# A change to a kernel

A Trainium2 kernel in raw Bass. Each change is traced through the code before it is run; then its result is given, and at the end why.

## The inputs

From the reference program:

~~~python
kernel_name = 'mk_conv_seq_d1_conv_nchw256_r4_8aa79f'
~~~

The reference program's inputs, by name, type and shape:

~~~text
x: float32 [16, 64, 16, 16]
L0_conv_norm1_g: float32 [64]
L0_conv_norm1_b: float32 [64]
L0_conv_in_w: float32 [192, 64]
L0_conv_in_b: float32 [192]
L0_conv_out_w: float32 [64, 64]
L0_conv_out_b: float32 [64]
L0_conv_proj_w: float32 [64, 64]
L0_conv_proj_b: float32 [64]
L0_conv_norm2_g: float32 [64]
L0_conv_norm2_b: float32 [64]
L0_conv_fc1_w: float32 [256, 64]
L0_conv_fc1_b: float32 [256]
L0_conv_fc2_w: float32 [64, 256]
L0_conv_fc2_b: float32 [64]
~~~

## The kernel

This version passes the check below. Parts that the changes do not touch are left out, as marked.

~~~python
from contextlib import ExitStack
import numpy as np
import concourse.bass as bass
from concourse import mybir
F32 = mybir.dt.float32
BF16 = mybir.dt.bfloat16
ALU = mybir.AluOpType
ACT = mybir.ActivationFunctionType
AX = mybir.AxisListType
B, C, HH, WW = 16, 64, 16, 16
WIN, SHIFT = 8, 4
HEADS = 8
D = C // HEADS
HIDDEN = 4 * C
EPS = 1e-6
P = 128
TOK = HH * WW
TILES = B // 2
L = WIN * WIN
BLK = TOK // P
GRP = BLK * 2
SLOTS = 4
RG = SLOTS * D
M2 = HIDDEN // P
STEP = 2 * TOK
STEPS = TILES // 2
ALL = TILES * TOK
QB = 4
VB = 5
AHEAD = 3
NV = 10
B1, BQK, QS, BV, OUTB, PROJB, B2, FC2B, FC1B = 0, 1, 2, 3, 4, 5, 6, 7, 8
E_VEC = 0
E_SEL = E_VEC + NV
E_SPREAD = E_SEL + 6
E_ONES = E_SPREAD + 24
E_SLOT = E_ONES + 32
E_ROW = E_SLOT + SLOTS
E_G1 = E_ROW + 2
E_IN = E_G1 + 2
EARLY = E_IN + 3 * C
LATE = HIDDEN + M2 * C + 2 * P + C
def swin_block_kernel(nc, x_tok_d, x_ch_d, early_d, ident_d, late_d, out_d):
    ctx = ExitStack()
    with ctx:
        def sb(name, shape, dtype=F32):
            return ctx.enter_context(nc.sbuf_tensor(name, shape, dtype))
        def bank(name, n=1):
            return ctx.enter_context(nc.psum_tensor(name, [P, n, 512], F32))
        def sem(name):
            return ctx.enter_context(nc.semaphore(name))
        x_tok = sb("x_tok", [P, ALL])
        x_ch = sb("x_ch", [P, ALL])
        early = sb("early", [P, EARLY])
        ident_sb = sb("ident_sb", [P, P])
        ident = ident_sb[:]
        late = sb("late", [P, LATE])
        vec = early[:, E_VEC:E_VEC + NV]
        sel6 = early[:, E_SEL:E_SEL + 6]
        spread8 = early[:, E_SPREAD:E_SPREAD + 8]
        spread16 = early[:, E_SPREAD + 8:E_SPREAD + 24]
        ones2 = early[:, E_ONES:E_ONES + 32]
        slot_mask = early[:, E_SLOT:E_SLOT + SLOTS]
        row_mask = early[:, E_ROW:E_ROW + 2]
        g1 = early[:, E_G1:E_G1 + 1]
# ... lines 66 to 88 left out
        minus_half = sb("minus_half", [P, GRP])
        xhat = sb("xhat", [P, 2, TOK])
        xn = sb("xn", [P, 2, TOK])
# ... lines 92 to 101 left out
        attn = sb("attn", [P, TOK])
        y_both = sb("y_both", [P, 2, ALL])
        y_all = y_both[:, 0, :]
        y_sq = y_both[:, 1, :]
        y_part = sb("y_part", [P, TOK])
        y_mean = sb("y_mean", [P, L])
        y_msq = sb("y_msq", [P, L])
        y_var_row = sb("y_var_row", [P, L])
        y_var = sb("y_var", [P, BLK, 32])
        rstd2 = sb("rstd2", [P, BLK, 2])
        rstd2_x = sb("rstd2_x", [P, 2, BLK, P])
        z_all = sb("z_all", [P, ALL])
        hidden = sb("hidden", [P, 2, M2, 2, STEP])
        result = sb("result", [P, 2, STEP])
        ps_s = bank("ps_s", 2)
        ps_t = bank("ps_t", 2)
        ps_m = bank("ps_m", 2)
        ps_u = bank("ps_u")
        ps_o = bank("ps_o")
        early_loaded = sem("early_loaded")
        ident_loaded = sem("ident_loaded")
        late_loaded = sem("late_loaded")
        xch_loaded = sem("xch_loaded")
        zeros_set = sem("zeros_set")
        half_set = sem("half_set")
        mean_w_set = sem("mean_w_set")
        masked_zeroed = [sem(f"masked_zeroed{i}") for i in range(QB)]
        vz_zeroed = sem("vz_zeroed")
# ... lines 130 to 151 left out
        xn_copied = sem("xn_copied")
        qk_projected = sem("qk_projected")
        v_projected = sem("v_projected")
        qk_first_copied = sem("qk_first_copied")
        qk_copied = sem("qk_copied")
        v_copied = sem("v_copied")
# ... lines 158 to 168 left out
        probs_done = sem("probs_done")
# ... lines 170 to 175 left out
        y_part_done = sem("y_part_done")
        y_done = sem("y_done")
        y_squared = sem("y_squared")
        y_summed = sem("y_summed")
        y_mean_done = sem("y_mean_done")
        y_var_row_done = sem("y_var_row_done")
        y_msq_done = sem("y_msq_done")
        y_var_done = sem("y_var_done")
        y_rstd_done = sem("y_rstd_done")
        y_rstd_wide = sem("y_rstd_wide")
        y_rstd_spread = sem("y_rstd_spread")
        z_done = sem("z_done")
        fc1_done = sem("fc1_done")
        gelu_done = sem("gelu_done")
        fc2_done = sem("fc2_done")
        result_done = sem("result_done")
        xtok_loaded = [sem(f"xtok_loaded{i}") for i in range(4)]
        stored = [sem(f"stored{s}") for s in range(STEPS)]
        XTOK = [(0, 1), (1, 2), (2, 4), (4, 8)]
        def bf16_high(ap):
            return ap.bitcast(BF16).rearrange("q (i b) -> q i b", b=2)[:, :, 1]
        def xtok_load(k):
            return next(i for i, (a, b) in enumerate(XTOK) if a <= k < b)
        def tile_ok(k):
            return 0 <= k < TILES
        def tokens(k):
            return slice(k * TOK, (k + 1) * TOK)
        def score_bank(k, w):
            return ps_t if k == 0 and w == 1 else ps_s
        def scores_t_bank(k, w):
            return ps_m if k >= TILES - 3 and w == 1 else ps_t
        SPLIT = (TILES - 5, TILES - 4)
        def store_parts(s):
            return [(0, STEP // 2), (STEP // 2, STEP)] if s == STEPS - 1 else [(0, STEP)]
        def spread_bank(k):
            if k < TILES - 4:
                return ps_m[:, 1, :]
            return (ps_u[:, 0, 0:], ps_u[:, 0, TOK:], ps_o[:, 0, 0:], ps_o[:, 0, TOK:])[k - TILES + 4]
        def fc1_bank(s, m):
            return (ps_s, ps_t, ps_m)[(2 * s + m) % 3]
        def fc2_bank(s, a=0):
            return ps_o if s == 2 else ps_m if a else ps_u
        block = ctx.enter_context(nc.Block())
        @block.sync
        def _(sp):
            def mask_heads(k, dst, src, done, heads=SLOTS):
                b = k % QB
# ... lines 223 to 242 left out
        def _(pe):
            def warm_up(products, ps=ps_t):
                for _ in range(products):
                    nc.tensor.matmul(ps[:, 0, 0:P], zeros[:], zeros[:], start=True, stop=True)
            def x_transpose(k):
                if k == 0:
                    pe.wait_ge(x_first_scaled, 1)
                    pe.wait_ge(ident_loaded, 16)
                else:
                    pe.wait_ge(x_scaled, k)
                if k >= 1:
                    pe.wait_ge(v_copied, 2 * k)
                for n in range(BLK):
                    ins = nc.tensor.transpose(ps_m[:, 0, n * P:(n + 1) * P],
                                              xhat[:, k % 2, n * P:(n + 1) * P], ident)
                ins.then_inc(x_transposed, 1)
            def project_qk(k):
                pe.wait_ge(xn_copied, k + 1)
                if k >= 2 * AHEAD + 1:
                    pe.wait_ge(z_done, k - 2 * AHEAD)
                for w in range(2):
                    r = slice(C * w, C * w + C)
                    for s in range(2):
                        ins = nc.tensor.matmul(ps_m[C * s:C * s + C, w, 0:TOK], w_qkv[r, C * s:C * s + C],
                                               xn[r, k % 2, :], start=True, stop=True, tile_position=(C * w, C * s))
                ins.then_inc(qk_projected, 1)
            def project_v(k):
                if k == 0:
                    pe.wait_ge(qk_copied, 1)
# ... lines 272 to 280 left out
            def project_qkv(k):
                project_qk(k)
                project_v(k)
# ... lines 284 to 301 left out
            def scores_t_ready(k, w):
                if w == 0:
                    pe.wait_ge(q_masked[k % QB], 64 * (k // QB) + (64 if k % QB else 32))
                if k == 0:
                    pe.wait_ge(q_masked_act, w + 1)
                if k + w == 0:
                    pe.wait_ge(max_found, 2)
                if k + w >= 1 and scores_t_bank(k, w) is ps_t:
                    pe.wait_ge(probs_done, 2 * k + w - (k > TILES - 3))
                if scores_t_bank(k, w) is ps_m:
                    pe.wait_ge(z_done, k - 3)
                    if k == TILES - 3:
                        pe.wait_ge(v_copied, 2 * TILES)
                    else:
                        pe.wait_ge(probs_done, 2 * k)
            def scores(k, w):
                scores_ready(k, w)
                for n in range(BLK):
                    for g in range(2):
                        for u in range(2):
                            ins = score_unit(score_bank(k, w), 0, qk, k, w, n, g, u)
                ins.then_inc(scores_done, 1)
# ... lines 324 to 335 left out
            def scores_t(j, w):
                scores_t_ready(j, w)
                for n in range(BLK):
                    for g in range(2):
                        for u in range(2):
                            score_unit(scores_t_bank(j, w), C, qk, j, w, n, g, u)
            def shift_scores(k, w):
                pe.wait_ge(max_spread, 2 * k + w + 1)
                if k + w == 0:
                    pe.wait_ge(minus_sel_made, 1)
                for e in range(2 if k == 0 else 1):
                    for g in range(2):
                        for u in range(2):
                            r = L * (u ^ g)
                            t = scores_t_bank(k, w)[L * u:L * u + L, g, :]
                            if k == 0:
                                ins = nc.tensor.matmul(t.rearrange("q (c e i) -> q c e i", c=8, e=2)[:, :, e, :],
                                                       minus_sel[r:r + L, 2 * e + g, :],
                                                       max_x[r:r + L, 0, w, 0:TOK].rearrange("q (c i) -> q c i", c=8),
                                                       start=False, stop=True, skip_group_check=True, tile_position=(r, L * u))
                            else:
                                ins = nc.tensor.matmul(t, minus_sel[r:r + L, 4 + g, :], max_x[r:r + L, k % 2, w, :],
                                                       start=False, stop=True, skip_group_check=True, tile_position=(r, L * u))
                ins.then_inc(scores_shifted, 1)
            def weigh_values(k, w):
                pe.wait_ge(probs_done, 2 * k + w + 1)
                if w == 0:
                    pe.wait_ge(v_copied, 2 * k + 2)
                    if k >= 1:
                        pe.wait_ge(sums_transposed, k)
                    if k in (0, VB - 1):
                        pe.wait_ge(vz_set, 4 if k else 2)
                u5 = ps_u[:, 0, :].rearrange("q (w n e g i) -> q w n e g i", w=2, n=BLK, e=2, g=2)
                for g in range(2):
                    for n in range(BLK):
                        for h in range(SLOTS):
                            c = ((g * BLK + n) * SLOTS + h) * L
                            ins = nc.tensor.matmul(u5[32 * h:32 * h + 32, w, n, :, g, :],
                                                   vz[:, k % VB, w, n, SLOTS * g + h, :], probs[:, w, c:c + L],
                                                   start=True, stop=True, tile_position=(0, 32 * h))
                ins.then_inc(values_weighed, 1)
            def project_out(k):
                pe.wait_ge(attn_done, k + 1)
                if k == 0:
                    pe.wait_ge(late_weights_made, 6)
                    pe.wait_ge(w_fc1_made, 1)
                if k >= 1:
                    pe.wait_ge(y_var_row_done, k)
                for j in range(4):
                    u, c = j // 2, 32 * (j % 2)
                    ins = nc.tensor.matmul(ps_o[32 * j:32 * j + 32, 0, 0:TOK], w_out[:, u, c:c + 32], attn[:],
                                           start=True, stop=True, tile_position=(0, 32 * j))
                ins.then_inc(out_projected, 1)
            def y_sum(k):
                pe.wait_ge(y_done, k + 1)
                pe.wait_ge(y_squared, k + 1)
                for j in range(4):
                    c = k * TOK + L * j
                    ins = nc.tensor.matmul(ps_o[32 * j:32 * j + 32, 0, 0:2 * L], ones2, y_both[:, :, c:c + L],
                                           start=True, stop=True, tile_position=(0, 32 * j))
                ins.then_inc(y_summed, 1)
            def y_spread(k):
                pe.wait_ge(y_rstd_wide, k + 1)
                if k < 2:
                    pe.wait_ge(v_copied, 2 * (k + 2 * AHEAD + 1))
                    if k == 1:
                        pe.wait_ge(z_done, 1)
                elif k < TILES - 4:
                    pe.wait_ge(probs_done, 2 * (k + 4))
                elif k == TILES - 4:
                    pe.wait_ge(sums_transposed, TILES)
                elif k == TILES - 2:
                    pe.wait_ge(y_var_done, TILES)
                for n in range(BLK):
                    ins = nc.tensor.transpose(spread_bank(k)[:, n * P:(n + 1) * P], rstd2_x[:, k % 2, n, :], ident)
                ins.then_inc(y_rstd_spread, 1)
            def fc1(s, m):
                i = 2 * s + m
                pe.wait_ge(z_done, 2 * s + 2)
                if i == 0:
                    pe.wait_ge(w_fc1_made, 1)
                if i in (1, 2):
                    pe.wait_ge(probs_done, 2 * TILES - 2 + i)
                if i >= 3:
                    pe.wait_ge(gelu_done, i - 2)
                for w in range(2):
                    r = slice(C * w, C * w + C)
                    ins = nc.tensor.matmul(fc1_bank(s, m)[:, w, :], w_fc1[r, m * P:(m + 1) * P],
                                           z_all[r, s * STEP:(s + 1) * STEP],
                                           start=True, stop=True, tile_position=(C * w, 0))
                ins.then_inc(fc1_done, 1)
            def fc2(s):
                pe.wait_ge(gelu_done, 2 * s + 2)
                if s == 0:
                    pe.wait_ge(z_done, TILES - 2)
                if s == 1:
                    pe.wait_ge(result_done, 1)
# ... lines 433 to 448 left out
            def late_products_bias():
                for m in range(M2):
                    nc.tensor.matmul(ps_o[:, 0, C + 1 + m:C + 2 + m], w_fc1_t[0:C, m * P:(m + 1) * P],
                                     vec[0:C, B2:B2 + 1], start=True, stop=True)
                nc.tensor.matmul(ps_o[:, 0, C + 3:C + 4], w_v_x, vec[0:C, B1:B1 + 1],
                                 start=True, stop=True).then_inc(late_products_done, 1)
            def fc1_mean():
                pe.wait_ge(w_fc1_scaled, 1)
                pe.wait_ge(late_weights_made, 5)
                nc.tensor.matmul(ps_o[:, 0, TOK:2 * TOK], mean_w[:], w_fc1_s[:],
                                 start=True, stop=True).then_inc(w_fc1_mean_done, 1)
            def bias_of_v():
                pe.wait_ge(late_weights_made, 5)
                for w in range(2):
                    ins = nc.tensor.matmul(ps_o[C * w:C * w + C, 0, C + 4:C + 5], w_out[:, 0, :], b_v[:],
                                           start=True, stop=True)
                ins.then_inc(late_products_done, 1)
# ... lines 466 to 476 left out
                late_products_bias()
            def slot(t):
                more = tile_ok(t + 1)
                if more:
                    scores_both(t + 1, 0, t, 0)
                else:
                    scores_t(t, 0)
                if t == 1:
                    x_transpose(AHEAD + 1)
                if t >= TILES - 2:
                    y_spread(t - AHEAD - 1)
                shift_scores(t, 0)
                if t == 1:
                    weigh_values(0, 1)
                if tile_ok(t + AHEAD):
                    project_qkv(t + AHEAD)
                if t >= 2:
                    weigh_values(t - 1, 1)
                    project_out(t - 2)
                if more:
                    scores_both(t + 1, 1, t, 1)
                else:
                    scores_t(t, 1)
                shift_scores(t, 1)
                if t == 1:
                    fc1_mean()
                    bias_of_v()
                if tile_ok(t + AHEAD + 1):
                    x_transpose(t + AHEAD + 1)
                if AHEAD <= t < TILES - 3:
                    y_spread(t - AHEAD)
                weigh_values(t, 0)
                if t >= 2:
                    y_sum(t - 2)
            pe.wait_ge(zeros_set, 1)
            warm_up(8)
            pe.wait_ge(early_loaded, 16)
            nc.tensor.matmul(ps_o[:, 0, 0:1], w_in_t[0:C, 0:2 * C], vec[0:C, B1:B1 + 1],
                             start=True, stop=True).then_inc(bias_product_done, 1)
            warm_up(3)
            pe.wait_ge(mean_w_set, 1)
            pe.wait_ge(w_in_scaled, 1)
            nc.tensor.matmul(ps_u[:, 0, 0:3 * C], mean_w[:], w_scaled[:],
                             start=True, stop=True).then_inc(w_in_mean_done, 1)
            warm_up(1)
            x_transpose(0)
# ... lines 523 to 531 left out
            project_qkv(1)
            warm_up(2, ps_u)
            first_slot()
            for t in range(1, TILES):
                slot(t)
            fc1(0, 0)
            fc1(0, 1)
            weigh_values(TILES - 1, 1)
            project_out(TILES - 2)
            fc1(1, 0)
            y_spread(TILES - 4)
            y_spread(TILES - 3)
            y_sum(TILES - 2)
            fc1(1, 1)
            project_out(TILES - 1)
            fc1(2, 0)
            y_sum(TILES - 1)
            fc2(0)
            fc1(2, 1)
            y_spread(TILES - 2)
            y_spread(TILES - 1)
            fc2(1)
# ... lines 554 to 558 left out
        def _(dve):
            def groups(ap):
                return ap.rearrange("q (n c) -> q n c", n=GRP)
            def ln1_stats(k):
                b = k % 2
                dve.wait_ge(xtok_loaded[xtok_load(k)], 16)
                if k >= 3:
                    dve.wait_ge(x_var_done, k - 2)
                for n in range(GRP):
                    c = k * TOK + n * C
                    nc.vector.bn_stats(stats1[:, b, n, :], x_tok[:, c:c + C]).then_inc(x_stats_done, 1)
                dve.wait_ge(x_stats_done, GRP * k + GRP)
                for n in range(GRP):
                    ins = nc.vector.bn_aggr(mv1[:, b, n, :], stats1[:, b, n, :])
                ins.then_inc(x_moments_done, 1)
            def ln1_var_first():
                dve.wait_ge(x_moments_done, 1)
                nc.vector.tensor_scalar(var1[:, 0, :], mv1[:, 0, :, 1], EPS, None, op0=ALU.add).then_inc(x_first_var_done, 1)
            def ln1_scale_first():
                dve.wait_ge(x_rstd_done, 1)
                nc.vector.tensor_tensor(groups(xhat[:, 0, :]), groups(x_tok[:, tokens(0)]),
                                        rstd1[:, 0, :].unsqueeze(2).to_broadcast([P, GRP, C]),
                                        op=ALU.mult).then_inc(x_first_scaled, 1)
            def find_max(k, w):
                dve.wait_ge(scores_done, 2 * k + w + 1)
                if k >= 1:
                    dve.wait_ge(max_transposed, 2 * k + w - 1)
                nc.vector.tensor_reduce(row_max[:, w, 0:16],
                                        score_bank(k, w)[:].rearrange("q g (h j) -> q (g h) j", j=L),
                                        axis=AX.X, op=ALU.max).then_inc(max_found, 1)
            def split_max(k, w):
                dve.wait_ge(max_found, 2 * k + w + 1)
                nc.vector.tensor_tensor(row_max[:, w, 16:32], row_max[:, w, 0:16], bf16_high(row_max[:, w, 0:16]),
                                        op=ALU.subtract).then_inc(max_split, 1)
            def transpose_max(k, w):
                dve.wait_ge(max_split, 2 * k + w + 1)
                if k >= 1:
                    dve.wait_ge(max_spread, 2 * k + w - 1)
                nc.vector.transpose(max_t[:, w, :], row_max[:, w, :]).then_inc(max_transposed, 1)
            def transpose_sums(k):
                dve.wait_ge(values_weighed, 2 * k + 2)
                if k >= 1:
                    dve.wait_ge(attn_scaled, k)
                nc.vector.transpose(sums[:].rearrange("q n r -> q (n r)"), ps_u[:, 0, :]).then_inc(sums_transposed, 1)
            def invert_sums(k):
                dve.wait_ge(sums_transposed, k + 1)
                nc.vector.reciprocal(recip[:], sums[:, :, 2 * D:2 * D + 2]).then_inc(recip_done, 1)
            def scale_attn(k):
                dve.wait_ge(recip_done, k + 1)
                if k >= 1:
                    dve.wait_ge(attn_done, k)
                nc.vector.tensor_tensor(attn_tok[:].rearrange("q n (u d) -> q n u d", u=2),
                                        sums[:, :, 0:2 * D].rearrange("q n (u d) -> q n u d", u=2),
                                        recip[:].unsqueeze(3).to_broadcast([P, 16, 2, D]),
                                        op=ALU.mult).then_inc(attn_scaled, 1)
            def transpose_attn(k):
                dve.wait_ge(attn_scaled, k + 1)
                if k >= 1:
                    dve.wait_ge(out_projected, k)
                nc.vector.transpose(attn[:], attn_tok[:].rearrange("q n e -> q (n e)")).then_inc(attn_done, 1)
            def residual(k):
                dve.wait_ge(out_projected, k + 1)
                if k == 0:
                    dve.wait_ge(xch_loaded, 16)
                    dve.wait_ge(late_weights_made, 6)
                nc.vector.scalar_tensor_tensor(y_all[:, tokens(k)], ps_o[:, 0, 0:TOK], b_out[:, 0:1], x_ch[:, tokens(k)],
                                               op0=ALU.add, op1=ALU.add).then_inc(y_done, 1)
            def ln2_var(k):
                if k >= TILES - 2:
                    dve.wait_ge(y_summed, k + 1)
                    dve.wait_ge(y_var_row_done, k)
                    nc.vector.tensor_copy(y_mean[:], ps_o[:, 0, 0:L]).then_inc(y_mean_done, 1)
                    dve.wait_ge(y_mean_done, k - TILES + 3)
                    nc.vector.tensor_tensor(y_msq[:], y_mean[:], y_mean[:], op=ALU.mult).then_inc(y_msq_done, 1)
                dve.wait_ge(y_msq_done, k + 1)
                if k >= 1:
                    dve.wait_ge(y_var_done, k)
                nc.vector.scalar_tensor_tensor(y_var_row[:], ps_o[:, 0, L:2 * L], EPS, y_msq[:],
                                               op0=ALU.add, op1=ALU.subtract).then_inc(y_var_row_done, 1)
                dve.wait_ge(y_var_row_done, k + 1)
                if k >= 1:
                    dve.wait_ge(y_rstd_done, k)
                nc.vector.transpose(y_var[:].rearrange("q b r -> q (b r)"), y_var_row[:]).then_inc(y_var_done, 1)
            def ln2_scale(k):
                dve.wait_ge(y_rstd_spread, k + 2 if k in (TILES - 4, TILES - 2) else k + 1)
                nc.vector.tensor_tensor(z_all[:, tokens(k)].rearrange("q (j b i) -> q j b i", j=4, b=BLK),
                                        y_all[:, tokens(k)].rearrange("q (j b i) -> q j b i", j=4, b=BLK),
                                        spread_bank(k)[:, 0:TOK].rearrange("q (b j i) -> q j b i", j=4, b=BLK),
                                        op=ALU.mult).then_inc(z_done, 1)
            def mask_k_first(w):
                if w == 0:
                    dve.wait_ge(qk_first_copied, 1)
                else:
                    dve.wait_ge(qk_copied, 1)
                for h in range(3):
                    ins = nc.vector.tensor_scalar(masked[0:C, 0, h, w], qk[C:P, 0, w], slot_mask[C:P, h:h + 1], None,
                                                  op0=ALU.mult)
                ins.then_inc(k_masked_dve, 1)
            def late_weights():
                dve.wait_ge(late_products_done, 1)
                for u in range(2):
                    nc.vector.tensor_scalar(w_out[:, u, :], ps_o[:, 0, 0:C], row_mask[:, u:u + 1], None,
                                            op0=ALU.mult).then_inc(late_weights_made, 1)
                nc.vector.tensor_tensor(b_fc1[:], ps_o[:, 0, C + 1:C + 1 + M2], vec[:, FC1B:FC1B + M2],
                                        op=ALU.add).then_inc(late_weights_made, 1)
# ... lines 664 to 667 left out
            def late_bias():
                dve.wait_ge(late_weights_made, 5)
                dve.wait_ge(late_products_done, 2)
                nc.vector.tensor_tensor(b_out[:], b_out[:], ps_o[:, 0, C + 4:C + 5], op=ALU.add).then_inc(late_weights_made, 1)
                dve.wait_ge(w_fc1_mean_done, 1)
                dve.wait_ge(w_fc1_scaled, 1)
                nc.vector.tensor_tensor(w_fc1[:], w_fc1_s[:], ps_o[:, 0, TOK:2 * TOK],
                                        op=ALU.subtract).then_inc(w_fc1_made, 1)
            def set_ones(first, last):
                v = vz[:, first:last].rearrange("q b w n h e -> q (b w n h) e")
                for u in range(2):
                    nc.vector.memset(v[L * u:L * u + L, :, 2 * D + u:2 * D + u + 1], 1.0).then_inc(vz_set, 1)
            def spread_max_first(w):
                dve.wait_ge(max_transposed, w + 1)
                nc.vector.tensor_tensor(max_x[:, 0, w, 0:TOK].rearrange("q (c i) -> q c i", c=8),
                                        bf16_high(max_t[:, w, :]).unsqueeze(1).to_broadcast([P, 8, 32]),
                                        spread8.unsqueeze(2).to_broadcast([P, 8, 32]),
                                        op=ALU.mult).then_inc(max_spread, 1)
            def mask_k_half(k):
                dve.wait_ge(qk_copied, k + 1)
                dve.wait_ge(masked_zeroed[k], 1)
                for h in (2, 3):
                    ins = nc.vector.tensor_scalar(masked[0:C, k, h], qk[C:P, k], slot_mask[C:P, h:h + 1], None,
                                                  op0=ALU.mult)
                ins.then_inc(k_masked_dve, 1)
            def finish(s):
                dve.wait_ge(y_done, 2 * s + 2)
                if s >= 2:
                    dve.wait_ge(stored[s - 2], 16)
                for i, (a, b) in enumerate(store_parts(s)):
                    dve.wait_ge(fc2_done, s + 1 + i)
                    nc.vector.scalar_tensor_tensor(result[:, s % 2, a:b], fc2_bank(s, a)[:, 0, a:b], vec[:, FC2B:FC2B + 1],
                                                   y_all[:, s * STEP + a:s * STEP + b],
                                                   op0=ALU.add, op1=ALU.add).then_inc(result_done, 1)
            def slot(t):
                if AHEAD < t < TILES - 2:
                    ln2_scale(t - AHEAD - 1)
                if tile_ok(t - AHEAD):
                    ln2_var(t - AHEAD)
                if tile_ok(t + 1):
                    find_max(t + 1, 0)
                if t >= TILES - 2:
                    ln2_scale(t - AHEAD - 1)
                if t == 0:
                    mask_k_half(2)
                if t >= 1 and tile_ok(t + AHEAD + 2):
                    ln1_stats(t + AHEAD + 2)
                if tile_ok(t - 1):
                    transpose_sums(t - 1)
                if tile_ok(t + 1):
                    split_max(t + 1, 0)
                if tile_ok(t - 2) and t - 2 not in SPLIT:
                    residual(t - 2)
                if tile_ok(t + 1):
                    transpose_max(t + 1, 0)
                if tile_ok(t - 1):
                    invert_sums(t - 1)
                if tile_ok(t + 1):
                    find_max(t + 1, 1)
                if tile_ok(t - 1):
                    scale_attn(t - 1)
                if tile_ok(t + 1):
                    split_max(t + 1, 1)
                if t == 0:
                    late_weights()
                if tile_ok(t + 1):
                    transpose_max(t + 1, 1)
                if t == 0:
                    dve.wait_ge(vz_zeroed, 2)
                    set_ones(VB - 1, VB)
                if tile_ok(t - 1):
                    transpose_attn(t - 1)
                if t == 1:
                    late_bias()
# ... lines 742 to 750 left out
            nc.vector.tensor_scalar(w_scaled[:, C:3 * C], w_in_t[:, C:3 * C], g1, None,
                                    op0=ALU.mult).then_inc(w_in_scaled, 1)
            ln1_stats(1)
            ln1_scale_first()
            dve.wait_ge(w_in_mean_done, 1)
            dve.wait_ge(w_in_scaled, 1)
            nc.vector.tensor_tensor(w_qkv[:], w_scaled[:], ps_u[:, 0, 0:3 * C], op=ALU.subtract).then_inc(w_qkv_made, 1)
            dve.wait_ge(bias_product_done, 1)
            nc.vector.tensor_scalar(b_qk[:], ps_o[:, 0, 0:1], vec[:, BQK:BQK + 1], vec[:, QS:QS + 1],
                                    op0=ALU.add, op1=ALU.mult).then_inc(b_qk_made, 1)
            ln1_stats(2)
            ln1_stats(3)
# ... lines 763 to 772 left out
            spread_max_first(1)
            ln1_stats(4)
            dve.wait_ge(vz_zeroed, 1)
            dve.wait_ge(vz_zeroed_dve, 1)
            dve.wait_ge(vz_zeroed_act, 2)
            set_ones(0, VB - 1)
            ln1_stats(5)
            for t in range(TILES):
                slot(t)
            ln2_var(TILES - 3)
            transpose_sums(TILES - 1)
            invert_sums(TILES - 1)
            residual(TILES - 2)
            scale_attn(TILES - 1)
            transpose_attn(TILES - 1)
            ln2_scale(TILES - 4)
            ln2_scale(TILES - 3)
            ln2_var(TILES - 2)
            residual(TILES - 1)
            ln2_var(TILES - 1)
            finish(0)
            ln2_scale(TILES - 2)
            ln2_scale(TILES - 1)
            finish(1)
            finish(2)
            finish(3)
        @block.scalar
        def _(act):
            def copy_xn(k):
                act.wait_ge(x_transposed, k + 1)
                if k >= 2:
                    act.wait_ge(v_projected, k - 1)
                nc.scalar.activation(xn[:, k % 2, :], ps_m[:, 0, 0:TOK], ACT.Copy).then_inc(xn_copied, 1)
            def copy_qk(k):
                act.wait_ge(v_projected, k + 1)
                if k >= QB:
                    act.wait_ge(scores_shifted, 2 * (k - QB) + 2)
                nc.scalar.activation(qk[:, k % QB], ps_m[:, :, 0:TOK], ACT.Identity,
                                     bias=b_qk[:, 0:1]).then_inc(qk_copied, 1)
            def copy_qk_first():
                act.wait_ge(qk_projected, 1)
                act.wait_ge(b_qk_made, 1)
                for w in range(2):
                    nc.scalar.activation(qk[:, 0, w], ps_m[:, w, 0:TOK], ACT.Identity,
                                         bias=b_qk[:, 0:1]).then_inc(qk_copied if w else qk_first_copied, 1)
            def copy_v(k):
                act.wait_ge(v_projected, k + 1)
                if k in (0, VB - 1):
                    act.wait_ge(vz_zeroed, 2 if k else 1)
                elif k == 1:
                    act.wait_ge(vz_zeroed_dve, 1)
# ... lines 824 to 827 left out
                for u in range(2):
                    r = slice(L * u, L * u + L)
                    nc.scalar.activation(
                        vz[r, k % VB, :, :, :, D * u:D * u + D].rearrange("q w n h d -> q w (n h) d"),
                        ps_m[r, :, TOK:TOK + P].rearrange("q w (m d) -> q w m d", d=D),
                        ACT.Copy).then_inc(v_copied, 1)
            def exponentiate(k, w):
                act.wait_ge(scores_shifted, 2 * k + w + 1)
                if k >= 1:
                    act.wait_ge(values_weighed, 2 * (k - 1) + w + 1)
                nc.scalar.activation(probs[:, w, :], scores_t_bank(k, w)[:].rearrange("q g c -> q (g c)"), ACT.Exp).then_inc(probs_done, 1)
            def bias_y(k):
                act.wait_ge(out_projected, k + 1)
                if k > SPLIT[0]:
                    act.wait_ge(y_done, k)
                nc.scalar.activation(y_part[:], ps_o[:, 0, 0:TOK], ACT.Identity, bias=b_out[:, 0:1]).then_inc(y_part_done, 1)
            def square_y(k):
                act.wait_ge(y_done, k + 1)
                nc.scalar.activation(y_sq[:, tokens(k)], y_all[:, tokens(k)], ACT.Square).then_inc(y_squared, 1)
            def mask_k_first():
                act.wait_ge(qk_copied, 1)
                act.wait_ge(masked_zeroed[0], 1)
                for w in range(2):
                    nc.scalar.activation(masked[0:C, 0, 3, w], qk[C:P, 0, w], ACT.Copy,
                                         scale=slot_mask[C:P, 3:4]).then_inc(k_masked_act, 1)
            def mask_q_first(w):
                for h in (2, 3):
                    ins = nc.scalar.activation(masked[C:P, 0, h, w], qk[0:C, 0, w], ACT.Copy, scale=slot_mask[0:C, h:h + 1])
                ins.then_inc(q_masked_act, 1)
            def square_mean(k):
                act.wait_ge(y_summed, k + 1)
                if k >= 1:
                    act.wait_ge(y_var_row_done, k)
                nc.scalar.activation(y_msq[:], ps_o[:, 0, 0:L], ACT.Square).then_inc(y_msq_done, 1)
            def gelu(s, m):
                act.wait_ge(fc1_done, 2 * s + m + 1)
# ... lines 864 to 869 left out
            def slot(t):
                exponentiate(t, 0)
                if tile_ok(t + AHEAD):
                    copy_qk(t + AHEAD)
                    copy_v(t + AHEAD)
                if t - 2 in SPLIT:
                    bias_y(t - 2)
                if tile_ok(t - 2):
                    square_y(t - 2)
                exponentiate(t, 1)
                if tile_ok(t + AHEAD + 1):
                    copy_xn(t + AHEAD + 1)
                if tile_ok(t - 2):
                    square_mean(t - 2)
            act.dma_start(early[:], early_d).then_inc(early_loaded, 16)
            act.dma_start(ident_sb[:], ident_d).then_inc(ident_loaded, 16)
            for i, (a, b) in enumerate(XTOK[2:], 2):
                act.dma_start(x_tok[:, a * TOK:b * TOK], x_tok_d[:, a * TOK:b * TOK]).then_inc(xtok_loaded[i], 16)
# ... lines 888 to 890 left out
            act.wait_ge(early_loaded, 16)
            nc.scalar.activation(minus_sel[:], sel6.unsqueeze(2).to_broadcast([P, 6, L]), ACT.Copy).then_inc(minus_sel_made, 1)
            act.wait_ge(zeros_set, 1)
            for b in (2, 3):
                nc.scalar.activation(vz[:, b].rearrange("q w n h e -> q (w n h e)"), zeros[:, 0:1].to_broadcast([P, 1024]),
                                     ACT.Copy).then_inc(vz_zeroed_act, 1)
            copy_xn(0)
            copy_qk_first()
# ... lines 899 to 905 left out
            act.wait_ge(late_loaded, 16)
            nc.scalar.activation(w_fc1_s[:], w_fc1_t, ACT.Copy, scale=g2).then_inc(w_fc1_scaled, 1)
            copy_xn(2)
            exponentiate(0, 0)
# ... lines 910 to 928 left out
        def _(pool):
            def groups(ap):
                return ap.rearrange("q (n c) -> q n c", n=GRP)
            def ln1_rstd(k):
                b = k % 2
                if k == 0:
                    pool.wait_ge(x_first_var_done, 1)
                else:
                    pool.wait_ge(x_moments_done, k + 1)
                    nc.gpsimd.tensor_scalar(var1[:, b, :], mv1[:, b, :, 1], 1.0, EPS,
                                            op0=ALU.mult, op1=ALU.add).then_inc(x_var_done, 1)
                    pool.wait_ge(x_var_done, k)
                nc.gpsimd.tensor_tensor(rstd1[:, b, :], var1[:, b, :], minus_half[:], op=ALU.pow).then_inc(x_rstd_done, 1)
            def ln1_scale(k):
                b = k % 2
                pool.wait_ge(x_rstd_done, k + 1)
                if k >= 2:
                    pool.wait_ge(x_transposed, k - 1)
                nc.gpsimd.tensor_tensor(groups(xhat[:, b, :]), groups(x_tok[:, tokens(k)]),
                                        rstd1[:, b, :].unsqueeze(2).to_broadcast([P, GRP, C]),
                                        op=ALU.mult).then_inc(x_scaled, 1)
            def spread_max(k, w):
                pool.wait_ge(max_transposed, 2 * k + w + 1)
                if k >= 2:
                    pool.wait_ge(scores_shifted, 2 * (k - 2) + w + 1)
                nc.gpsimd.tensor_tensor(max_x[:, k % 2, w, :].rearrange("q (n i) -> q n i", n=16),
                                        bf16_high(max_t[:, w, :]).unsqueeze(1).to_broadcast([P, 16, 32]),
                                        spread16.unsqueeze(2).to_broadcast([P, 16, 32]),
                                        op=ALU.mult).then_inc(max_spread, 1)
            def ln2_rstd(k):
                pool.wait_ge(y_var_done, k + 1)
                if k >= 1:
                    pool.wait_ge(y_rstd_wide, k)
                nc.gpsimd.tensor_tensor(rstd2[:], y_var[:, :, 0:2],
                                        minus_half[:].rearrange("q (n w) -> q n w", n=BLK), op=ALU.pow).then_inc(y_rstd_done, 1)
            def ln2_widen(k):
                pool.wait_ge(y_rstd_done, k + 1)
                if k >= 2:
                    pool.wait_ge(y_rstd_spread, k - 1)
                nc.gpsimd.tensor_scalar(rstd2_x[:, k % 2].rearrange("q w (u c) -> q w u c", u=2),
                                        rstd2[:].unsqueeze(3).to_broadcast([P, BLK, 2, C]), 1.0, None,
                                        op0=ALU.mult).then_inc(y_rstd_wide, 1)
            def residual(k):
                pool.wait_ge(y_part_done, k - SPLIT[0] + 1)
                nc.gpsimd.tensor_tensor(y_all[:, tokens(k)], y_part[:], x_ch[:, tokens(k)], op=ALU.add).then_inc(y_done, 1)
            def zero_values(b):
                nc.gpsimd.memset(vz[:, b].rearrange("q w n h e -> q (w n h e)"), 0.0).then_inc(vz_zeroed, 1)
            def slot(t):
                if t >= 1:
                    spread_max(t, 1)
                if tile_ok(t - AHEAD):
                    ln2_rstd(t - AHEAD)
                    ln2_widen(t - AHEAD)
                if t - 2 in SPLIT:
                    residual(t - 2)
                if tile_ok(t + 1):
                    spread_max(t + 1, 0)
                if tile_ok(t + AHEAD + 2):
                    ln1_rstd(t + AHEAD + 2)
                    ln1_scale(t + AHEAD + 2)
            def zero_masked(b):
                nc.gpsimd.memset(masked[:, b].rearrange("q h w t -> q (h w t)"), 0.0).then_inc(masked_zeroed[b], 1)
            nc.gpsimd.memset(minus_half[:], -0.5).then_inc(half_set, 1)
            zero_masked(1)
            zero_masked(2)
            zero_values(0)
            pool.wait_ge(half_set, 1)
            ln1_rstd(0)
            ln1_rstd(1)
            ln1_scale(1)
            pool.wait_ge(early_loaded, 16)
            ln1_rstd(2)
            ln1_scale(2)
            pool.wait_ge(max_found, 1)
            zero_masked(3)
            ln1_rstd(3)
            ln1_scale(3)
            zero_values(VB - 1)
            ln1_rstd(4)
            ln1_scale(4)
            for t in range(TILES):
                slot(t)
            for k in range(TILES - 3, TILES):
                ln2_rstd(k)
                ln2_widen(k)
def kernel(**inputs):
    import concourse.bacc as bacc
    from concourse.bass_utils import run_bass_kernel_spmd
    a = {k.replace("L0_conv_", ""): np.asarray(v) for k, v in inputs.items()}
    f = a["x"].dtype
    xr = np.roll(a["x"], (-SHIFT, -SHIFT), (2, 3)).reshape(2, TILES, C, HH // WIN, WIN, WW // WIN, WIN)
    x_ch = xr.transpose(5, 2, 1, 0, 3, 4, 6).reshape(P, ALL)
    x_tok = xr.transpose(5, 4, 6, 1, 3, 0, 2).reshape(P, ALL)
    q = np.arange(P)
    ident = np.eye(P, dtype=f)
    row_ch = (q // D // 2 % 2 * SLOTS + q // 32) * D + q % D
    qk_ch = (q % C // 32 * SLOTS + q % SLOTS) * D + q % 32 // SLOTS
    slot_mask = np.zeros((P, SLOTS), f)
    slot_mask[q, q % SLOTS] = 1
    in_w = np.concatenate([a["in_w"][qk_ch[:C]], a["in_w"][C + qk_ch[:C]], a["in_w"][2 * C:]], 0)
    sel6 = np.zeros((P, 6), f)
    sel6[q, q // 32 % 2 * 2 + q % 16 // 8] = -1
    sel6[q, 4 + q % 16 // 8] = -1
    spread8 = np.zeros((P, 8), f)
    spread8[q, q % 8] = 1
    spread16 = np.zeros((P, 8, 2), f)
    spread16[q, q % 8, q // 32 % 2] = 1
    ones2 = np.zeros((P, 32), f)
    ones2[q, q // C] = 1.0 / C
    row_mask = np.zeros((P, 2), f)
    row_mask[q, q // D % 2] = 1
    def twice(v):
        return np.concatenate([v, v], 0)
    in_b = a["in_b"]
    q_scale = np.where(q < C, float(D) ** -0.5, 1.0).astype(f)
    vecs = np.stack([twice(a["norm1_b"]), np.concatenate([in_b[:C][qk_ch[:C]], in_b[C:2 * C][qk_ch[:C]]]), q_scale, in_b[2 * C:][row_ch],
                     twice(a["out_b"]), twice(a["proj_b"]), twice(a["norm2_b"]),
                     twice(a["fc2_b"]), a["fc1_b"][:P], a["fc1_b"][P:]], 1)
    early = np.concatenate([vecs, sel6, spread8, spread16.reshape(P, 16), ones2, slot_mask, row_mask,
                            twice(a["norm1_g"])[:, None], twice(a["norm2_g"])[:, None], twice(in_w.T)], 1)
    late = np.concatenate([twice(a["fc1_w"].T),
                           a["fc2_w"].T.reshape(M2, P, C).transpose(1, 0, 2).reshape(P, M2 * C),
                           twice(a["in_w"][2 * C:].T[:, row_ch]), twice(a["out_w"][:, row_ch]),
                           twice(a["proj_w"].T)], 1)
    nc = bacc.Bacc("TRN2", target_bir_lowering=False, num_devices=1)
    arrays, args = {}, []
    for name, v in (("x_tok_d", x_tok), ("x_ch_d", x_ch), ("early_d", early), ("ident_d", ident), ("late_d", late)):
        arrays[name] = np.ascontiguousarray(v)
        args.append(nc.dram_tensor(name, v.shape, mybir.dt.from_np(v.dtype), kind="ExternalInput").ap())
    args.append(nc.dram_tensor("out_d", (P, ALL), F32, kind="ExternalOutput").ap())
    swin_block_kernel(nc, *args)
    r = run_bass_kernel_spmd(nc, [arrays], core_ids=[0])
    out = np.asarray(r.results[0]["out_d"]).reshape(2, C, TILES, 2, HH // WIN, WIN, WIN)
    out = out.transpose(3, 2, 1, 4, 5, 0, 6).reshape(B, C, HH, WW)
    return np.roll(out, (SHIFT, SHIFT), (2, 3))
~~~

## The check

Each version is built for the chip and then run in the instruction-level simulator with its race detector on. The run must end, and the outputs must be finite and agree with the reference within bounds. A version can fail by a data race, a semaphore race, a deadlock, NaN or inf, wrong values, a read of memory that it has not written, or a refusal by the build. The simulator fills memory that was never written with NaN and refuses most reads of bytes that still belong to an earlier tile. The race detector takes semaphore waits and drains, with what follows from them, as order. Queue order serves between TensorE's matmuls and transposes, except in the row-tile case below; on another engine it does not order a compute instruction's write after an earlier compute instruction's read, whatever the distance. It also counts as data races, when nothing orders them, two engines on one PSUM bank and 32-partition quadrant, reads included; two matmuls from different row tiles of one tiling mode into one bank and quadrant; and two Pool instructions in which different Q7 cores both read or both write the same 16 partitions, the cores being counted from each operand's start partition. A wait on an engine's compute instruction covers its earlier compute instructions. Most reads of SBUF or PSUM bytes last written under another tensor's name are refused, padding included.

## Change 1, to the kernel above

~~~diff
--- before.py
+++ after.py
@@ -52,8 +52,7 @@
         x_tok = sb("x_tok", [P, ALL])
         x_ch = sb("x_ch", [P, ALL])
         early = sb("early", [P, EARLY])
-        ident_sb = sb("ident_sb", [P, P])
-        ident = ident_sb[:]
+        ident_sb = sb("ident_sb", [P, C])
         late = sb("late", [P, LATE])
         vec = early[:, E_VEC:E_VEC + NV]
         sel6 = early[:, E_SEL:E_SEL + 6]
@@ -108,16 +107,16 @@
         y_msq = sb("y_msq", [P, L])
         y_var_row = sb("y_var_row", [P, L])
         y_var = sb("y_var", [P, BLK, 32])
-        rstd2 = sb("rstd2", [P, BLK, 2])
-        rstd2_x = sb("rstd2_x", [P, 2, BLK, P])
+        rstd2 = sb("rstd2", [P, 2, BLK, 2])
         z_all = sb("z_all", [P, ALL])
         hidden = sb("hidden", [P, 2, M2, 2, STEP])
         result = sb("result", [P, 2, STEP])
         ps_s = bank("ps_s", 2)
         ps_t = bank("ps_t", 2)
         ps_m = bank("ps_m", 2)
-        ps_u = bank("ps_u")
-        ps_o = bank("ps_o")
+        ps_uo = bank("ps_uo", 2)
+        ps_u = ps_uo[:, 0:1, :]
+        ps_o = ps_uo[:, 1:2, :]
         early_loaded = sem("early_loaded")
         ident_loaded = sem("ident_loaded")
         late_loaded = sem("late_loaded")
@@ -182,7 +181,6 @@
         y_msq_done = sem("y_msq_done")
         y_var_done = sem("y_var_done")
         y_rstd_done = sem("y_rstd_done")
-        y_rstd_wide = sem("y_rstd_wide")
         y_rstd_spread = sem("y_rstd_spread")
         z_done = sem("z_done")
         fc1_done = sem("fc1_done")
@@ -209,8 +207,8 @@
             return [(0, STEP // 2), (STEP // 2, STEP)] if s == STEPS - 1 else [(0, STEP)]
         def spread_bank(k):
             if k < TILES - 4:
-                return ps_m[:, 1, :]
-            return (ps_u[:, 0, 0:], ps_u[:, 0, TOK:], ps_o[:, 0, 0:], ps_o[:, 0, TOK:])[k - TILES + 4]
+                return ps_m[:, :, P:2 * P]
+            return ps_uo[:, :, TOK + P * (k % 2):TOK + P * (k % 2) + P]
         def fc1_bank(s, m):
             return (ps_s, ps_t, ps_m)[(2 * s + m) % 3]
         def fc2_bank(s, a=0):
@@ -253,8 +251,12 @@
                 if k >= 1:
                     pe.wait_ge(v_copied, 2 * k)
                 for n in range(BLK):
-                    ins = nc.tensor.transpose(ps_m[:, 0, n * P:(n + 1) * P],
-                                              xhat[:, k % 2, n * P:(n + 1) * P], ident)
+                    for u in range(2):
+                        r = slice(L * u, L * u + L)
+                        for w in range(2):
+                            ins = nc.tensor.matmul(ps_m[C * w:C * w + C, u, n * L:(n + 1) * L],
+                                                   xhat[r, k % 2, n * P + C * w:n * P + C * w + C], ident_sb[r, :],
+                                                   start=True, stop=True, tile_position=(L * u, C * w))
                 ins.then_inc(x_transposed, 1)
             def project_qk(k):
                 pe.wait_ge(xn_copied, k + 1)
@@ -395,7 +397,7 @@
                                            start=True, stop=True, tile_position=(0, 32 * j))
                 ins.then_inc(y_summed, 1)
             def y_spread(k):
-                pe.wait_ge(y_rstd_wide, k + 1)
+                pe.wait_ge(y_rstd_done, k + 1)
                 if k < 2:
                     pe.wait_ge(v_copied, 2 * (k + 2 * AHEAD + 1))
                     if k == 1:
@@ -404,10 +406,16 @@
                     pe.wait_ge(probs_done, 2 * (k + 4))
                 elif k == TILES - 4:
                     pe.wait_ge(sums_transposed, TILES)
-                elif k == TILES - 2:
-                    pe.wait_ge(y_var_done, TILES)
-                for n in range(BLK):
-                    ins = nc.tensor.transpose(spread_bank(k)[:, n * P:(n + 1) * P], rstd2_x[:, k % 2, n, :], ident)
+                elif k >= TILES - 2:
+                    pe.wait_ge(z_done, k - 1)
+                for b in range(BLK):
+                    for v in range(2):
+                        r = slice(L * v, L * v + L)
+                        for w in range(2):
+                            half = spread_bank(k)[C * w:C * w + C, v, :].rearrange("q (j b i) -> q j b i", j=2, b=BLK)
+                            ins = nc.tensor.matmul(half[:, :, b, :],
+                                                   rstd2[r, k % 2, b, w:w + 1].to_broadcast([L, C]), ident_sb[r, :],
+                                                   start=True, stop=True, tile_position=(L * v, C * w))
                 ins.then_inc(y_rstd_spread, 1)
             def fc1(s, m):
                 i = 2 * s + m
@@ -641,9 +649,9 @@
                 nc.vector.transpose(y_var[:].rearrange("q b r -> q (b r)"), y_var_row[:]).then_inc(y_var_done, 1)
             def ln2_scale(k):
                 dve.wait_ge(y_rstd_spread, k + 2 if k in (TILES - 4, TILES - 2) else k + 1)
-                nc.vector.tensor_tensor(z_all[:, tokens(k)].rearrange("q (j b i) -> q j b i", j=4, b=BLK),
-                                        y_all[:, tokens(k)].rearrange("q (j b i) -> q j b i", j=4, b=BLK),
-                                        spread_bank(k)[:, 0:TOK].rearrange("q (b j i) -> q j b i", j=4, b=BLK),
+                nc.vector.tensor_tensor(z_all[:, tokens(k)].rearrange("q (v i) -> q v i", v=2),
+                                        y_all[:, tokens(k)].rearrange("q (v i) -> q v i", v=2),
+                                        spread_bank(k),
                                         op=ALU.mult).then_inc(z_done, 1)
             def mask_k_first(w):
                 if w == 0:
@@ -802,7 +810,9 @@
                 act.wait_ge(x_transposed, k + 1)
                 if k >= 2:
                     act.wait_ge(v_projected, k - 1)
-                nc.scalar.activation(xn[:, k % 2, :], ps_m[:, 0, 0:TOK], ACT.Copy).then_inc(xn_copied, 1)
+                nc.scalar.activation(xn[:, k % 2, :].rearrange("q (n u i) -> q u n i", n=BLK, u=2),
+                                     ps_m[:, :, 0:P].rearrange("q u (n i) -> q u n i", n=BLK),
+                                     ACT.Copy).then_inc(xn_copied, 1)
             def copy_qk(k):
                 act.wait_ge(v_projected, k + 1)
                 if k >= QB:
@@ -957,17 +967,10 @@
                                         op=ALU.mult).then_inc(max_spread, 1)
             def ln2_rstd(k):
                 pool.wait_ge(y_var_done, k + 1)
-                if k >= 1:
-                    pool.wait_ge(y_rstd_wide, k)
-                nc.gpsimd.tensor_tensor(rstd2[:], y_var[:, :, 0:2],
-                                        minus_half[:].rearrange("q (n w) -> q n w", n=BLK), op=ALU.pow).then_inc(y_rstd_done, 1)
-            def ln2_widen(k):
-                pool.wait_ge(y_rstd_done, k + 1)
                 if k >= 2:
                     pool.wait_ge(y_rstd_spread, k - 1)
-                nc.gpsimd.tensor_scalar(rstd2_x[:, k % 2].rearrange("q w (u c) -> q w u c", u=2),
-                                        rstd2[:].unsqueeze(3).to_broadcast([P, BLK, 2, C]), 1.0, None,
-                                        op0=ALU.mult).then_inc(y_rstd_wide, 1)
+                nc.gpsimd.tensor_tensor(rstd2[:, k % 2], y_var[:, :, 0:2],
+                                        minus_half[:].rearrange("q (n w) -> q n w", n=BLK), op=ALU.pow).then_inc(y_rstd_done, 1)
             def residual(k):
                 pool.wait_ge(y_part_done, k - SPLIT[0] + 1)
                 nc.gpsimd.tensor_tensor(y_all[:, tokens(k)], y_part[:], x_ch[:, tokens(k)], op=ALU.add).then_inc(y_done, 1)
@@ -978,7 +981,6 @@
                     spread_max(t, 1)
                 if tile_ok(t - AHEAD):
                     ln2_rstd(t - AHEAD)
-                    ln2_widen(t - AHEAD)
                 if t - 2 in SPLIT:
                     residual(t - 2)
                 if tile_ok(t + 1):
@@ -1010,7 +1012,6 @@
                 slot(t)
             for k in range(TILES - 3, TILES):
                 ln2_rstd(k)
-                ln2_widen(k)
 def kernel(**inputs):
     import concourse.bacc as bacc
     from concourse.bass_utils import run_bass_kernel_spmd
@@ -1020,7 +1021,7 @@
     x_ch = xr.transpose(5, 2, 1, 0, 3, 4, 6).reshape(P, ALL)
     x_tok = xr.transpose(5, 4, 6, 1, 3, 0, 2).reshape(P, ALL)
     q = np.arange(P)
-    ident = np.eye(P, dtype=f)
+    ident = np.tile(np.eye(C, dtype=f), (2, 1))
     row_ch = (q // D // 2 % 2 * SLOTS + q // 32) * D + q % D
     qk_ch = (q % C // 32 * SLOTS + q % SLOTS) * D + q % 32 // SLOTS
     slot_mask = np.zeros((P, SLOTS), f)
~~~

### Trace

**Step 1. The hunks in order.**
- `ident_sb` shrinks to `[P, C]`, and the name `ident` goes.
- `rstd2` becomes `[P, 2, BLK, 2]`, and `rstd2_x` goes. `ps_u` and `ps_o` become views of a two-bank `ps_uo`.
- Semaphore `y_rstd_wide` goes.
- `spread_bank`: early tiles use columns 128:256 of both `ps_m` banks. Late tiles use columns from 256 of both `ps_uo` banks.
- `x_transpose`: eight 64x64 matmuls into columns 0:128 of `ps_m` banks 0 and 1.
- `y_spread`: waits on `y_rstd_done`, and on `z_done` for k >= 6. It issues eight matmuls into two banks.
- `ln2_scale` and `copy_xn`: read two banks.
- Pool: `ln2_widen` goes, and `ln2_rstd` takes over its `y_rstd_spread` wait.
- Host: `ident` is two stacked 64x64 identities.

**Step 2. Shapes, names and first writes.** Does any use of the removed names survive? In the printed lines `ident` occurs only in the two transposes, which are both replaced. `ident_sb` is loaded by `act.dma_start(ident_sb[:], ident_d)`, and the host array is 128x64, so sizes agree. `ps_u[:, 0, ...]` on a `[P, 1, 512]` view means what it did before. `rstd2` is written for slot `k % 2` by `ln2_rstd(k)` before `y_rstd_done` reaches k+1, which `y_spread` waits for. `ident_loaded` is awaited at k == 0. No unwritten read appears.

**Step 3. Arithmetic of the transpose.** The matmul contracts token rows 64u..64u+63 with an identity, so channel c of half w lands at `ps_m[64w+c, u, 64n+i]`. `copy_xn` maps (u, n, i) to position n*128+u*64+i, the old column order. Values hold.

**Step 4. Arithmetic of the spread.** Stationary `rstd2[r, k%2, b, w:w+1]` is broadcast over 64 columns and the moving operand is the identity, so output column 32j+i takes the rstd of partition 64v+32j+i. It lands at (j, b, i) of bank v. Token index v*128+j*64+b*32+i equals the old (j4, b, i) with j4 = 2v+j. Output shape `[64, 2, 32]` against 64 moving columns holds 64 elements on both sides. Both SBUF operands start on the same partition, 0 or 64, matching the row tile. fp32 operands and PSUM output are legal for TensorE.

**Step 5. Row tiles.** Can two row tiles meet in one bank? In `x_transpose`, row tile u writes only bank u. In `y_spread`, row tile v writes only bank v. `project_qk` uses row tile w for bank w, the same pairing. `project_v` is partly left out. In `ps_uo`, `y_sum`, `project_out` and `weigh_values` use 128-row tiles at (0, 32j), another tiling mode. No row-tile fault shows.

**Step 6. Pool reuse of `rstd2`.** `ln2_rstd(2)` overwrites slot 0 and waits for `y_rstd_spread >= 1`, thus after `y_spread(0)` has read it. `ln2_rstd(7)` waits for 6, which `y_spread(5)` supplies. For `y_var`, `ln2_var(k)` waits `y_rstd_done >= k`, so the previous reader is finished. These close.

**Step 7. `x_transpose` against the DVE read.** Bank 0 is now also read by `ln2_scale`. In PE slot 4, `project_qk(7)` waits `z_done >= 1`, so `ln2_scale(0)` has finished before the bank is rewritten. `x_transpose(7)`, in slot 3, precedes `y_spread(0)`, hence also `ln2_scale(0)`. For k=1, `y_spread` waits `z_done >= 1`. `scores_t` into `ps_m` waits `z_done >= k-3`; for k=6 that is 3, covering `ln2_scale(2)`. This direction is ordered.

**Step 8. `y_spread` against the ACT read of the transpose.** TILES is 8 and AHEAD is 3. PE slot 3 ends with `x_transpose(7)` and then `y_spread(0)`, followed by the next value products. ACT slot 3 runs `exponentiate(3, 0)`, `copy_qk(6)`, `copy_v(6)`, `square_y(1)`, `exponentiate(3, 1)`, then `copy_xn(7)`. Does anything put `copy_xn(7)` before `y_spread(0)`?

The waits of `y_spread(0)` are `y_rstd_done >= 1` and `v_copied >= 2 * (0 + 6 + 1) = 14`. Each `copy_v` gives two increments, so 14 means `copy_v(6)`, two activations earlier than `copy_xn(7)`.

`y_rstd_done` 1 comes from Pool `ln2_rstd(0)`, after DVE `ln2_var(0)`, after ACT `square_mean(0)`, which ends ACT slot 2. Pool's preceding `spread_max(3, 1)` depends on DVE and on old `scores_shifted` values. None reaches `copy_xn(7)`.

The other direction is open too: `copy_xn(7)` waits only `x_transposed >= 8` and `v_projected >= 6`, neither of which comes after `y_spread(0)`.

The old code put the spread in bank 1 while `copy_xn` read bank 0. Now `copy_xn` reads `ps_m[:, :, 0:P]`, both banks, and the spread writes `ps_m[:, v, 128:256]`, both banks. Columns are disjoint, but the Trainium skill's PSUM page says a TensorE write and a ScalarE read in one bank and quadrant collide even at disjoint columns. This is an unordered pair on both banks and all four quadrants.

**Step 9. Are other slots affected the same way?** In slot 4, `tile_ok(8)` is false, so no `copy_xn` accompanies `y_spread(1)`. Tiles 2 and 3 wait `probs_done` 12 and 14, after every `copy_xn`. The `ps_m` conflict is found at slot 3 only.

**Step 10. The tail.** `y_spread(4)` once wrote `ps_u` only; it now writes `ps_o` at columns 256:384 too. It waits `y_rstd_done >= 5` and `sums_transposed >= 8`. DVE runs `transpose_sums(7)`, `invert_sums(7)`, then `residual(6)`, which reads `ps_o[:, 0, 0:TOK]` after `out_projected` 7. `project_out(6)` precedes `y_spread(4)` on PE, and PE does not wait for `y_done` 7 until `y_sum(6)`, which follows both spreads. So `residual(6)` and `y_spread(4)` are a second unordered pair in one bank, again with disjoint columns.

**Step 11. Deadlock check.** `y_spread(6)` waits `z_done >= 5` and `y_spread(7)` waits 6. `ln2_scale(4)` and `ln2_scale(5)` need `y_rstd_spread` 6, given by `y_spread(5)` beforehand. `fc2(0)` already needs `z_done` 6. No cycle appears.

**Step 12. Weighing.** Numbers and shapes hold, and no hang is visible. Two PSUM bank conflicts lack any ordering chain. The first met is `y_spread(0)` against `copy_xn(7)`, and the second is `y_spread(4)` against `residual(6)`. Since the detector judges by semaphore order, the missing wait should count regardless of timing. The forecast is a data race.

Verdict before the run: it fails with a data race (chance of passing: 4 in 100).

### Result

The version failed with a data race.

~~~text
PsumBankConflict: PSUM bank conflict (core 0): Activation READ(ps_m) and the earlier PE WRITE(ps_m) both use PSUM bank 4, partitions 0-31, and nothing orders them: the earlier instruction is PE instruction #474 and engine Activation is only synchronized with PE instructions through #469.
Prior Instruction I-723 :  PE Matmult out=[dt.float32@ps_m_set+160:[[1024, 64], [64, 2], [1, 32]]] in=[dt.float32@ident_sb_set:[[64, 64], [1, 64]], dt.float32@rstd2_set+2:[[8, 64], [0, 64]]] start_tensor_calc=True stop_tensor_calc=True tile_size=(64, 64) tile_position=(0, 0) 
Current Instruction I-1878 : ACT Activation wait:S[v_projected]>=6 out=[dt.float32@xn_set+256:[[512, 128], [64, 2], [128, 2], [1, 64]]] in=[dt.float32@ps_m_set:[[1024, 128], [512, 2], [1, 128]], 0, 1, 0] func=ActivationFunctionType.Copy  update:S[xn_copied]++1
~~~

## Trying a fix

Step 8 found it: PE #474 is `y_spread(0)` writing `ps_m` from column 160; Activation, with `v_projected >= 6`, is `copy_xn(7)`, synchronized only through #469. Step 10's `residual(6)` needs order too, as do `y_sum(6)`, `y_spread(6)` and `fc2(1)`, whose banks the widened spread now shares.

~~~diff
--- before.py
+++ after.py
@@ -392,4 +392,6 @@
                 pe.wait_ge(y_done, k + 1)
                 pe.wait_ge(y_squared, k + 1)
+                if k == TILES - 2:
+                    pe.wait_ge(z_done, TILES - 2)
                 for j in range(4):
                     c = k * TOK + L * j
@@ -401,4 +403,5 @@
                 if k < 2:
                     pe.wait_ge(v_copied, 2 * (k + 2 * AHEAD + 1))
+                    pe.wait_ge(xn_copied, TILES)
                     if k == 1:
                         pe.wait_ge(z_done, 1)
@@ -407,6 +410,7 @@
                 elif k == TILES - 4:
                     pe.wait_ge(sums_transposed, TILES)
+                    pe.wait_ge(y_done, TILES - 1)
                 elif k >= TILES - 2:
-                    pe.wait_ge(z_done, k - 1)
+                    pe.wait_ge(result_done, 1)
                 for b in range(BLK):
                     for v in range(2):
@@ -439,4 +443,5 @@
                 if s == 1:
                     pe.wait_ge(result_done, 1)
+                    pe.wait_ge(z_done, TILES)
                 if s == STEPS - 1:
                     pe.wait_ge(result_done, 2)
~~~

`xn_copied >= 8` orders `copy_xn(7)` before `y_spread(0)`. In the tail, `y_done >= 7` covers `residual(6)`, `z_done >= 6` protects `ln2_scale(4)` and `ln2_scale(5)` from `y_sum(6)`, `result_done >= 1` keeps `finish(0)` and `ln2_var(7)` before `y_spread(6)`, and `z_done >= 8` keeps `fc2(1)` off `ps_u`. Every awaited instruction depends only on earlier PE work, so no cycle appears. Left-out score, `project_v` and `fc2` lines are the remaining risk; a pass is likely. Chance of passing: 86 in 100.

The patched version passed the check.

The pass confirms the added order as a set under the check, not on a chip. No run tested the four tail waits alone. The patch cures the bank conflict and keeps the two-bank layout. It gives up overlap: `y_spread(6)` now waits for `finish(0)`, and `fc2(1)` for `ln2_scale(7)`. For k = 1 the wait on `xn_copied` repeats what `project_qk(7)` already awaited. The printed lines show no further place to mend.

## Why change 1 failed

The deciding rule, in the check and in the Trainium skill's PSUM page, is that two engines in one bank and quadrant conflict even at disjoint columns. Before the change the copy and the spread needed no semaphore between them, because they used different banks of `ps_m`. A chip would be harmed whenever the two overlap: the skill page reports PSUM_COLLISION and wrong reads.

The trace in hindsight. Step 8 decided it. Its "two activations earlier than `copy_xn(7)`" is false: by its own list `copy_v(6)` is three earlier, with two in between; the finding stands. Step 10's second pair is sound by the code, but no run showed it alone. The trace omitted that `ln2_scale(0)` and `copy_xn(7)`, both reading the `ps_m` banks, were also unordered in the failing version; the wait on `xn_copied` closes that pair too.

Step 12's "Numbers and shapes hold" and its count of two conflicts are false. `y_spread(6)` writes columns 256:384 of both `ps_uo` banks after `fc2(0)` on PE, while `finish(0)` still has to read all 512 columns of `ps_u`, and nothing in the failing version makes the spread wait for it. The same spread is also unordered there against the `ps_o` read in `ln2_var(7)`, because its wait for `y_var_done` 8 was replaced by `z_done` 5. Four reads that the wider spread added were open as well: `ln2_scale(4)` and `ln2_scale(5)` read `ps_o` against `y_sum(6)`, and `ln2_scale(6)` and `ln2_scale(7)` read `ps_u` against `fc2(1)`. The patched version orders all of these. The failing run settles only the bank 4 pair.

To carry over. When a layout change spreads a PSUM operand over more banks, list every other engine's access to each added bank in the quadrants that the operand covers, and find the semaphore chain for each pair, disjoint columns included. Waits chosen for the old bank may stop short of the newly shared reader.
